# Pacing of the last two token groups' row dispatch on the GpSimd queue

A Trainium2 kernel in raw Bass, reviewed for correctness before it was run.

## The reference

~~~python
import numpy as np
import jax
import jax.numpy as jnp
def _softmax(x, axis=-1):
    return jax.nn.softmax(x, axis=axis)
def _gelu(x):
    return jax.nn.gelu(x, approximate=True)
def _silu(x):
    return jax.nn.silu(x)
def _sigmoid(x):
    return jax.nn.sigmoid(x)
def _layernorm(x, axis=-1, eps=1e-05):
    m = jnp.mean(x, axis=axis, keepdims=True)
    v = jnp.var(x, axis=axis, keepdims=True)
    return (x - m) / jnp.sqrt(v + eps)
def _scatter_add(tgt, idx, src, axis=0):
    return tgt.at[idx].add(src)
def _segment_sum(src, seg, n):
    return jax.ops.segment_sum(src, seg, n)
kernel_name = 'mk_flamingo_gated_d1_seqx_r8_34ac9a'
def setup_inputs(seed: int=0):
    np.random.seed(seed)
    _w = jnp.asarray
    def _rec_inputs():
        import jax
        import jax.numpy as jnp
        _rk = jax.random.key(seed)
        x = 0.0003765 + 1 * jax.random.normal(jax.random.fold_in(_rk, 1), (16, 128, 256), jnp.float32)
        _lenS = 128 - jax.random.randint(jax.random.fold_in(_rk, 7), (16,), 0, max(1, 128 // 4) + 1, jnp.int32)
        _lenS2 = 128 - jax.random.randint(jax.random.fold_in(_rk, 8), (16,), 0, max(1, 128 // 4) + 1, jnp.int32)
        _ctx_2048P = jax.random.normal(jax.random.fold_in(_rk, 11), (16, 16, 256), jnp.float32)
        _ctx_2048c = jax.random.dirichlet(jax.random.fold_in(_rk, 511), 0.3 * jnp.ones((16,), jnp.float32), (16, 128))
        _ctx_2048t = jnp.einsum('bsk,bkd->bsd', _ctx_2048c, _ctx_2048P)
        _ctx_2048t = _ctx_2048t * jax.lax.rsqrt(jnp.mean(jnp.square(_ctx_2048t)) + 1e-12) * 0.953939
        ctx_2048 = -0.000292821 + 1.00034 * (_ctx_2048t + 0.3 * jax.random.normal(jax.random.fold_in(_rk, 611), (16, 128, 256), jnp.float32))
        _g = jax.random.normal(jax.random.fold_in(_rk, 9001), (2, 1), jnp.float32)
        _g = jnp.sign(_g) * jnp.maximum(jnp.abs(_g), 1.0) + (_g == 0) * 1.0
        g_xattn = _g[0]
        g_ffn = _g[1]
        return (x, ctx_2048, g_xattn, g_ffn)
    x, ctx_2048, g_xattn, g_ffn = _rec_inputs()
    def _L0_xattn_setup():
        import jax, jax.numpy as jnp
        import numpy as np
        key = jax.random.key(seed)
        k1, k2, k3, k4, k5 = jax.random.split(key, 5)
        B, D_MODEL, L = (2, 128, 256)
        HEAD_DIM = 8
        H = D_MODEL // HEAD_DIM
        return {'k': jax.random.normal(k1, (B, D_MODEL, L), dtype=jnp.float32), 'v': jax.random.normal(k2, (B, D_MODEL, L), dtype=jnp.float32), 'q': jax.random.normal(k3, (B, D_MODEL, L), dtype=jnp.float32), 'ssm_kernel': jax.random.normal(k4, (H, L), dtype=jnp.float32), 'D': jax.random.normal(k5, (H,), dtype=jnp.float32), 'head_dim': HEAD_DIM}
    _L0_xattn_all = _L0_xattn_setup()
    _L0_xattn_in = {k: v for k, v in _L0_xattn_all.items() if k in ('ssm_kernel', 'D')}
    del _L0_xattn_all
    def _L0_ffn_setup():
        import jax, jax.numpy as jnp
        import numpy as np
        B, S, H = (2, 256, 256)
        E, K, F = (32, 4, 176)
        FS = 704
        EPS = 1e-06
        CAP = 128
        key = jax.random.key(seed)
        ks = jax.random.split(key, 10)
        s = 0.02
        return {'hidden_states': jax.random.normal(ks[0], (B, S, H), jnp.float32), 'w_norm': 1.0 + 0.02 * jax.random.normal(ks[1], (H,), jnp.float32), 'w_router': s * jax.random.normal(ks[2], (H, E), jnp.float32), 'w_gate': s * jax.random.normal(ks[3], (E, H, F), jnp.float32), 'w_up': s * jax.random.normal(ks[4], (E, H, F), jnp.float32), 'w_down': s * jax.random.normal(ks[5], (E, F, H), jnp.float32), 'sw_gate': s * jax.random.normal(ks[6], (H, FS), jnp.float32), 'sw_up': s * jax.random.normal(ks[7], (H, FS), jnp.float32), 'sw_down': s * jax.random.normal(ks[8], (FS, H), jnp.float32), 'w_shared_gate': s * jax.random.normal(ks[9], (H, 1), jnp.float32)}
    _L0_ffn_all = _L0_ffn_setup()
    _L0_ffn_in = {k: v for k, v in _L0_ffn_all.items() if k in ('w_norm', 'w_router', 'w_gate', 'w_up', 'w_down', 'sw_gate', 'sw_up', 'sw_down', 'w_shared_gate')}
    del _L0_ffn_all
    return {'x': x, 'ctx_2048': ctx_2048, 'g_xattn': g_xattn, 'g_ffn': g_ffn, 'L0_xattn_ssm_kernel': _L0_xattn_in['ssm_kernel'], 'L0_xattn_D': _L0_xattn_in['D'], 'L0_ffn_w_norm': _L0_ffn_in['w_norm'], 'L0_ffn_w_router': _L0_ffn_in['w_router'], 'L0_ffn_w_gate': _L0_ffn_in['w_gate'], 'L0_ffn_w_up': _L0_ffn_in['w_up'], 'L0_ffn_w_down': _L0_ffn_in['w_down'], 'L0_ffn_sw_gate': _L0_ffn_in['sw_gate'], 'L0_ffn_sw_up': _L0_ffn_in['sw_up'], 'L0_ffn_sw_down': _L0_ffn_in['sw_down'], 'L0_ffn_w_shared_gate': _L0_ffn_in['w_shared_gate']}
def reference(x, ctx_2048, g_xattn, g_ffn, L0_xattn_ssm_kernel, L0_xattn_D, L0_ffn_w_norm, L0_ffn_w_router, L0_ffn_w_gate, L0_ffn_w_up, L0_ffn_w_down, L0_ffn_sw_gate, L0_ffn_sw_up, L0_ffn_sw_down, L0_ffn_w_shared_gate):
    import jax
    import jax.numpy as jnp
    def _L0_xattn_ref(k, v, q, ssm_kernel, D, head_dim):
        import jax, jax.numpy as jnp
        import numpy as np
        B, HD, L = k.shape
        H = HD // head_dim
        fft_size = 2 * L
        k_ = k.reshape(B, H, head_dim, L)
        v_ = v.reshape(B, H, head_dim, L)
        q_ = q.reshape(B, H, head_dim, L)
        kv = jnp.einsum('bhil,bhjl->bijhl', k_, v_)
        kv_f = jnp.fft.rfft(kv, n=fft_size)
        kernel_f = jnp.fft.rfft(ssm_kernel, n=fft_size)
        y = jnp.fft.irfft(kv_f * kernel_f, n=fft_size)[..., :L]
        out = y + kv * D[None, None, None, :, None]
        out = jnp.einsum('bijhl,bhil->bjhl', out, q_)
        out = jnp.transpose(out, (0, 2, 1, 3)).reshape(B, H * head_dim, L)
        return out.astype(k.dtype)
    def _L0_ffn_ref(hidden_states, w_norm, w_router, w_gate, w_up, w_down, sw_gate, sw_up, sw_down, w_shared_gate):
        import jax, jax.numpy as jnp
        import numpy as np
        B, S, H = (2, 256, 256)
        E, K, F = (32, 4, 176)
        FS = 704
        EPS = 1e-06
        CAP = 128
        inp = hidden_states
        xf = inp.astype(jnp.float32)
        var = jnp.mean(xf * xf, axis=-1, keepdims=True)
        x = (w_norm * (xf * jax.lax.rsqrt(var + EPS))).astype(inp.dtype)
        Bq, Sq, Hq = x.shape
        x = x.reshape(-1, Hq)
        T = Bq * Sq
        logits = x @ w_router
        probs = jax.nn.softmax(logits.astype(jnp.float32), axis=-1)
        w_topk, sel = jax.lax.top_k(probs, K)
        w_topk = w_topk.astype(x.dtype)
        flat_e = sel.reshape(-1)
        order = jnp.argsort(flat_e)
        sorted_e = flat_e[order]
        counts = jnp.zeros((E,), jnp.int32).at[flat_e].add(1)
        starts = jnp.cumsum(counts) - counts
        pos = jnp.arange(T * K) - starts[sorted_e]
        tok = order // K
        valid = pos < CAP
        dest = jnp.where(valid, pos, CAP)
        buf = jnp.zeros((E, CAP + 1, Hq), x.dtype).at[sorted_e, dest].set(x[tok])
        buf = buf[:, :CAP]
        g = jnp.einsum('ech,ehf->ecf', buf, w_gate)
        u = jnp.einsum('ech,ehf->ecf', buf, w_up)
        y = jnp.einsum('ecf,efh->ech', jax.nn.silu(g) * u, w_down)
        wv = w_topk.reshape(-1)[order] * valid.astype(x.dtype)
        gath = y[sorted_e, jnp.minimum(pos, CAP - 1)]
        out = jnp.zeros((T, Hq), x.dtype).at[tok].add(gath * wv[:, None])
        sh = jax.nn.silu(x @ sw_gate) * (x @ sw_up) @ sw_down
        sh = jax.nn.sigmoid(x @ w_shared_gate) * sh
        out = out + sh
        return inp + out.reshape(Bq, Sq, Hq)
    x = x + jnp.tanh(g_xattn[0]) * _L0_xattn_ref(ctx_2048, ctx_2048, _layernorm(x, axis=-1), L0_xattn_ssm_kernel, L0_xattn_D, 8)
    x = x + jnp.tanh(g_ffn[0]) * _L0_ffn_ref(_layernorm(x, axis=-1), L0_ffn_w_norm, L0_ffn_w_router, L0_ffn_w_gate, L0_ffn_w_up, L0_ffn_w_down, L0_ffn_sw_gate, L0_ffn_sw_up, L0_ffn_sw_down, L0_ffn_w_shared_gate)
    return x
_drawn_inputs = setup_inputs
def setup_inputs(seed=0):
    import zlib
    import numpy as np
    out = dict(_drawn_inputs(seed))
    spreads = {}
    factors = {'L0_ffn_w_norm': 8.0,
     'L0_ffn_w_router': 8.0,
     'L0_ffn_w_gate': 8.0,
     'L0_ffn_w_up': 8.0,
     'L0_ffn_w_down': 8.0,
     'L0_ffn_sw_gate': 8.0,
     'L0_ffn_sw_up': 8.0,
     'L0_ffn_sw_down': 8.0,
     'L0_ffn_w_shared_gate': 8.0}
    for name, (base, spread) in spreads.items():
        noise = np.random.default_rng([zlib.crc32(name.encode()), seed]).standard_normal(out[name].shape)
        drawn = base * np.exp(spread * noise) if base else spread * noise
        out[name] = jnp.asarray(drawn.astype(out[name].dtype))
    for name, factor in factors.items():
        out[name] = (out[name] * factor).astype(out[name].dtype)
    return out
~~~

## The kernel before

This version passed the check below.

Parts that the change does not touch are left out, as marked.

~~~python
from contextlib import ExitStack
import concourse.bass as bass
from concourse import mybir
F32 = mybir.dt.float32
F32R = mybir.dt.float32r
BF16 = mybir.dt.bfloat16
U32 = mybir.dt.uint32
ALU = mybir.AluOpType
ACT = mybir.ActivationFunctionType
AX = mybir.AxisListType
P = 128
B, S, L = 16, 128, 256
HD = 8
H = S // HD
G, GB = 4, 4
NP_ = H // 2
E, K, F = 32, 4, 176
FC = F // 2
CAP = 128
FS = 704
NF = FS // P
FR = FS - NF * P
NJ = NF + 1
UNITS = NJ + GB
ROW = L + E + 1
NR = E + 1
ACCR = B * S + CAP
KPAD = 384
KVR = 8
HPART = (2, 2, 4, 8)
NPRE, NW, NX, NO = 5, 16, 8, 8
CLOSE, SOLO, OWN = 23, 26, 2
ADDED = E - OWN
OHN = 512
ONEHOT_AT = 28
LOAD2_AT, LOAD1_AT = 23, 26
ADD2_AT, ADD1_AT = 25, 28
FAR = 1.0e6
LN_EPS, RMS_EPS = 1e-5, 1e-6
UNIT_AT = {(1, 6): 0, (1, 7): 1,
           (2, 0): 2, (2, 1): 3, (2, 2): 4, (2, 3): 5, (2, 4): 6, (2, 5): 7, (2, 6): 8, (2, 7): 9,
           (3, 0): 10, (3, 1): 11, (3, 2): 12, (3, 3): 13, (3, 4): 14, (3, 5): 15, (3, 6): 16, (3, 7): 17}
LATE = 18
TWICE = range(20, 32)
WARM = 6
UNITS_EXPERT = range(32, 40)
UNIT_STEP = {25: (32,), 26: (33,), 27: (34,), 29: (35, 36, 37), 30: (38, 39)}
def flamingo_block(nc, x, ctx_in, g_xattn, g_ffn, ssm_kernel, ssm_D, w_norm, w_router, w_gate, w_up,
                   w_down, sw_gate, sw_up, sw_down, w_shared_gate, out):
    scratch_k = nc.dram_tensor("taps", [H, KPAD], F32).ap()
    buf = nc.dram_tensor("dispatched", [E * CAP, ROW], F32).ap()
    accs = [nc.dram_tensor(f"expert_sum{i}", [ACCR, L], F32).ap() for i in range(3)]
    with ExitStack() as stack:
        def sb(name, shape, dt=F32):
            return stack.enter_context(nc.sbuf_tensor(name, shape, dt))
        def ps(name, shape):
            return stack.enter_context(nc.psum_tensor(name, shape, F32))
        def sem(name):
            return stack.enter_context(nc.semaphore(name))
# ... lines 60 to 68 left out
        WGU, WD = 2 * 2 * F, 2 * L
        WSLOT = WGU + WD
# ... lines 71 to 73 left out
        with nc.sbuf_tensor("arena", [P, n_arena], F32) as arena:
# ... lines 75 to 80 left out
        TT = c[0].rearrange("m (h l) -> m h l", h=H)
# ... lines 82 to 84 left out
        Z = c[4].rearrange("l (a e j i) -> l a e j i", a=2, e=16, j=HD)
# ... lines 86 to 105 left out
        with nc.sbuf_tensor("shared", [P, sum(s_sizes)], F32) as shared:
            pass
        LO, HI = 0, 1
# ... lines 109 to 154 left out
        ex = sb("ex", [P, GB, E])
        esum = sb("esum", [P, GB])
        ez = sb("ez", [P, GB])
        sgf = sb("sgf", [P, G, GB])
        oh = sb("oh", [P, GB, K, E])
        M = sb("M", [P, GB, E], BF16)
        carry = sb("carry", [P, E])
        rk = sb("rk", [P, GB, E])
        ge = sb("ge", [P, GB, E])
        pk = sb("pk", [P, GB, K, E])
        dst = sb("dst", [P, GB, K])
        dsu = sb("dsu", [P, 2, GB * K], U32)
        ide = sb("ide", [P, NO], U32)
        Y = ps("Y", [P, 4, 512])
        pg = ps("pg", [P, 512])
        pu = ps("pu", [P, 512])
        pd = ps("pd", [P, 512])
        pm = ps("pm", [P, 512])
        first_banks = [pg, pu, pd, pm]
        def k_bank(g, b):
            return first_banks[b] if g == 0 else pd[:, 0:2 * P]
        def q_bank(g, b):
            return Y[:, b] if g == 0 else pd[:, 2 * P:4 * P]
        def late_bank(t, half):
            return pd if t == G - 1 and half else pm
        def in_y(n):
            return n in TWICE and (NJ * (n // UNITS) + n % UNITS) % 2 == 0
        def gate_out(n):
            return pd[:] if n == TWICE[-1] else Y[:, 0] if in_y(n) else pg[:]
        def up_out(n):
            return pm[:] if n == TWICE[-1] else Y[:, 1] if in_y(n) else pu[:]
        def down_out(n):
            b = n % UNITS - NJ
            return ((Y[:, 2], Y[:, 3], pu, pg)[b] if n in TWICE else (pu, pg)[b % 2])[:, 0:L]
        def own_out(i):
            return (Y[:, 2], Y[:, 0], Y[:, 1], pm, pu, pg, pd, Y[:, 3])[i][:, 0:2 * L]
        def gu_out(e):
            return Y[:, e % 2, 0:2 * F]
        def xt_out(e):
            return Y[:, 2, 0:2 * CAP]
        def at_out(e):
            return pm[0:FC, 0:2 * CAP]
        def y_out(e):
            return (pd[:], Y[:, 3])[e % 2][:, 0:L]
        names = """ker_in k_zero taps_ready taps_out gate_in wr_in wn_in wr_ready sw_in swd_in w_high w_low
            buf_init acc_init z_ready ident_ready consts out_done tanh_done
            stats_ready rq_ready nbq_ready q_ready k_tr q_tr k_evac q_evac kv_ready conv_done y_used o_ready
            oT_done x1_half x1_ready powed nb_ready coef_ready act_own xn_ready base_ready xn_tr xnT_f xnT_high xnT_low
            lg_done lg_ready nmx_ready topk_ready ix_done exp_done m_ready rank_done rank_used dst_ready rows_ready
            gate_done up_done silu_done act_ready down_done down_used dve pool
            e_tr e_xT e_gu e_silu e_act e_atr e_aT e_y e_yout sum2_used iota_ready onehot_done y_high y_low own_done fin_add""".split()
        s = {n: sem(n) for n in names}
        x_sem = [sem(f"x_in{g}") for g in range(G)]
        ctx_sem = [sem(f"ctx_in{i}") for i in range(GB)]
        disp_sem = [sem(f"dispatched{t}") for t in range(G)]
        hankel_sem = [sem(f"hankel_in{i}") for i in range(len(HPART))]
        gu_sem = [sem(f"gate_up_weights_in{i}") for i in range(NW)]
        wd_sem = [sem(f"down_weights_in{i}") for i in range(NW)]
        xe_sem = [sem(f"xe_in{i}") for i in range(NX)]
        add_sem = [sem(f"added{i}") for i in range(3)]
        FINE = (2, 1, 1)
        fin_sem = [[sem(f"sum{a}_in{i}") for i in range(FINE[a] * G)] for a in range(3)]
        def sum_of(e):
            if e < CLOSE:
                return e % 3
            return e % 2 if e < SOLO else 0
        def adds_before(e):
            return 16 * sum(sum_of(i) == sum_of(e) for i in range(e))
        def all_added(a):
            return 16 * sum(sum_of(e) == a for e in range(ADDED))
        def load_x(eng, g):
            eng.dma_start(x_sb[:, GB * g:GB * g + GB, :],
                          x[GB * g:GB * g + GB].rearrange("b s l -> s b l")).then_inc(x_sem[g], 16)
        def load_ctx(eng, t):
            eng.dma_start(ctx_st[:, t % GB, :], ctx_in[t]).then_inc(ctx_sem[t % GB], 16)
        block = stack.enter_context(nc.Block())
        @block.sync
        def _(sp):
            sp.dma_start(d_sb[:], ssm_D.rearrange("(h o) -> h o", o=1)).then_inc(s["ker_in"], 16)
            sp.dma_start(k_raw, ssm_kernel).then_inc(s["ker_in"], 16)
            sp.wait_ge(s["taps_ready"], 1)
            sp.dma_start(scratch_k, kp).then_inc(s["taps_out"], 16)
            load_x(sp, 1)
            sp.wait_ge(s["taps_out"], 16)
            for i, hn in enumerate(HPART):
                h0 = sum(HPART[:i])
                sp.dma_start(TT[:, h0:h0 + hn, :],
                             bass.AP(scratch_k.tensor, scratch_k.offset + h0 * KPAD, [[1, P], [KPAD, hn], [1, L]])
                             ).then_inc(hankel_sem[i], 16)
            def more_ctx(g):
                for t in range(GB * g, GB * g + GB):
                    sp.wait_ge(s["k_tr"], t - GB + 1)
                    load_ctx(sp, t)
            more_ctx(1)
            sp.dma_start(gates[:, 0:1], g_xattn.partition_broadcast(P)).then_inc(s["gate_in"], 16)
            sp.dma_start(gates[:, 1:2], g_ffn.partition_broadcast(P)).then_inc(s["gate_in"], 16)
            sp.dma_start(wr[:, :, 0:E], w_router.rearrange("(p c) e -> p c e", c=2)).then_inc(s["wr_in"], 16)
            sp.dma_start(wsg[:], w_shared_gate.rearrange("(p c) e -> p (c e)", c=2)).then_inc(s["wr_in"], 16)
            sp.dma_start(wn[:], w_norm.rearrange("(p c) -> p c", c=2)).then_inc(s["wn_in"], 16)
            load_x(sp, 2)
            for j, w in enumerate((sw_gate, sw_up)):
                w = w.rearrange("(p c) f -> p c f", c=2)
                rest = 2 * NF * P + j * FR
                sp.dma_start(swgu_raw[:, :, j * NF * P:(j + 1) * NF * P], w[:, :, 0:NF * P]).then_inc(s["sw_in"], 16)
                sp.dma_start(swgu_raw[:, :, rest:rest + FR], w[:, :, NF * P:]).then_inc(s["sw_in"], 16)
            more_ctx(2)
            load_x(sp, 3)
            sp.wait_ge(s["z_ready"], 1)
            sp.dma_start(buf.rearrange("(e p) r -> p e r", p=P),
                         zrow[:].rearrange("p (o r) -> p o r", o=1).broadcast_to([P, E, ROW])).then_inc(s["buf_init"], 16)
            sp.dma_start(swd[:, 0:NF, :], sw_down[0:NF * P, :].rearrange("(j p) l -> p j l", p=P)).then_inc(s["swd_in"], 16)
            sp.dma_start(swd[0:FR, NF, :], sw_down[NF * P:FS, :]).then_inc(s["swd_in"], 16)
            def weights(e):
                w = e % NW
                for j, src in enumerate((w_gate, w_up)):
                    sp.dma_start(wgu[w][:, j], src[e].rearrange("(p c) f -> p c f", c=2)).then_inc(gu_sem[w], 16)
                sp.dma_start(wd[w], w_down[e].rearrange("(p c) f -> p c f", c=2)).then_inc(wd_sem[w], 16)
            for a in accs:
                sp.dma_start(a.rearrange("(n p) l -> p n l", p=P),
                             zrow[:, 0:L].rearrange("p (o r) -> p o r", o=1).broadcast_to([P, ACCR // P, L])).then_inc(s["acc_init"], 16)
            for e in range(NPRE):
                weights(e)
            more_ctx(3)
            sp.wait_ge(s["conv_done"], NP_ * G)
            sp.wait_ge(s["o_ready"], NP_ * G)
            sp.wait_ge(s["oT_done"], 2 * G)
            for e in range(NPRE, NW):
                if e >= NPRE + 2:
                    sp.wait_ge(wd_sem[e - 2], 16)
                weights(e)
            def load_xe(e):
                sp.dma_start(xe[:, e % NX, :], buf[e * CAP:(e + 1) * CAP, :]).then_inc(xe_sem[e % NX], 16)
            for t in range(G):
                sp.wait_ge(disp_sem[t], 16 * GB * K)
            for e in range(NX):
                load_xe(e)
            def load_sum(a, i):
                if i == 0:
                    sp.wait_ge(add_sem[a], all_added(a))
                if a:
                    sp.wait_ge(s["e_y"], (0, LOAD1_AT, LOAD2_AT)[a] + i)
                elif i == 0:
                    sp.wait_ge(s["sum2_used"], 1)
                n = FINE[a] * G
                rows_ = B * S // n
                sp.dma_start(sums[a][:, i * B // n:(i + 1) * B // n], accs[a][i * rows_:(i + 1) * rows_, :].rearrange("(b p) l -> p b l", p=P)
                             ).then_inc(fin_sem[a][i], 16)
            PACE = [7 * j // 4 for j in range(E - NW)]
            for e in range(E):
                for j in range(E - NW):
                    if PACE[j] == e:
                        sp.wait_ge(s["e_y"], e + 1)
                        weights(j + NW)
                if e + NX < E:
                    sp.wait_ge(s["e_yout"], e + 1)
                    load_xe(e + NX)
                if LOAD2_AT <= e < LOAD2_AT + G:
                    load_sum(2, e - LOAD2_AT)
                if LOAD1_AT <= e < LOAD1_AT + G:
                    load_sum(1, e - LOAD1_AT)
            for i in range(2 * G):
                load_sum(0, i)
            sp.wait_ge(s["out_done"], 16 * 2 * G)
        @block.gpsimd
        def _(pool):
            n = [0]
            def link(ins):
                n[0] += 1
                ins.then_inc(s["pool"], 1)
                pool.wait_ge(s["pool"], n[0])
            pool.memset(kp[:, L:KPAD], 0.0).then_inc(s["k_zero"], 1)
            link(pool.memset(ident[:], 0.0))
            pool.affine_select(out=ident[:], in_=ident[:], compare_op=ALU.not_equal, fill=1.0, base=0,
                               pattern=[[-1, P]], channel_multiplier=1).then_inc(s["ident_ready"], 1)
            link(pool.memset(neg_half[:], -0.5))
            last_slot = pool.to_reg(E * CAP - 1)
            last_row = pool.to_reg(ACCR - 1)
            link(pool.memset(zrow[:], 0.0))
            link(pool.iota(ide[:, 0:1], pattern=[[0, 1]], base=B * S, channel_multiplier=1))
            pool.tensor_copy(zrow[:, ROW - 1:ROW], ide[:, 0:1]).then_inc(s["z_ready"], 1)
            def query_pow(g):
                pool.wait_ge(s["stats_ready"], g + 1)
                pool.tensor_tensor(rq[:], vq[:], neg_half[:, 0:GB], ALU.pow).then_inc(s["rq_ready"], 1)
            def products(g, p):
                pool.wait_ge(s["k_evac"], GB * (g + 1))
                if g:
                    pool.wait_ge(s["conv_done"], NP_ * (g - 1) + p + 1)
                k = kT[:, g % 2, p]
                o = kv[:, p % KVR].rearrange("m e (a r t) -> m e a r t", a=3, r=4)
                for blk, (lo, hi) in enumerate(((0, 0), (0, 4), (4, 4))):
                    i0 = k[:, :, lo:lo + 4].rearrange("m e (r t) -> m e r t", t=1).broadcast_to([P, 16, 4, 4])
                    i1 = k[:, :, hi:hi + 4].rearrange("m e (t r) -> m e t r", t=1).broadcast_to([P, 16, 4, 4])
                    ins = pool.tensor_tensor(o[:, :, blk], i0, i1, ALU.mult)
                ins.then_inc(s["kv_ready"], 1)
            def send(t, i):
                if i == 0:
                    pool.wait_ge(s["buf_init"], 16)
                    pool.wait_ge(s["dst_ready"], t + 1)
                    pool.wait_ge(s["rows_ready"], t + 1)
                    pool.wait_ge(s["xn_ready"], t + 1)
                for j in range(2 * i, 2 * i + 2):
                    pool.indirect_dma_start(buf, bass.IndirectOffsetOnAxis(ap=dsu[:, t % 2, j:j + 1], axis=0),
                                            rows[:, t % 2, j // K, :], None, bounds_check=last_slot, oob_is_err=False
                                            ).then_inc(disp_sem[t], 16)
            def token_pow(t):
                pool.wait_ge(s["x1_ready"], t + 1)
                pool.tensor_tensor(rs[:].rearrange("p a b -> p (a b)"), vs[:].rearrange("p a b -> p (a b)"), neg_half[:],
                                   ALU.pow).then_inc(s["powed"], 1)
            def xn_low(t, c):
                pool.wait_ge(s["xnT_high"], 2 * t + c + 1)
                pool.tensor_tensor(xnT[LO][:, t % 2, c], xnT_f[:, c], f32(xnT[HI][:, t % 2, c]), ALU.subtract
                                   ).then_inc(s["xnT_low"], 1)
            query_pow(0)
            products(0, 0)
            products(0, 1)
            link(pool.memset(ones[:], 1.0))
            link(pool.affine_select(out=tri[:], in_=ones[:], compare_op=ALU.is_gt, fill=0.0, base=0,
                                    pattern=[[1, P]], channel_multiplier=-1))
            query_pow(1)
            products(0, 2)
            link(pool.iota(iota_e[:], pattern=[[1, E]], base=0, channel_multiplier=0, allow_small_or_imprecise_dtypes=True))
            link(pool.iota(slot0[:], pattern=[[CAP, E]], base=0, channel_multiplier=0, allow_small_or_imprecise_dtypes=True))
            link(pool.iota(limit[:], pattern=[[CAP, E]], base=CAP, channel_multiplier=0, allow_small_or_imprecise_dtypes=True))
            link(pool.iota(tok[:], pattern=[[S, B]], base=0, channel_multiplier=1, allow_small_or_imprecise_dtypes=True))
            link(pool.tensor_copy(carry[:], slot0[:]))
            pool.sem_inc(s["consts"], 1)
            for p in range(3, NP_):
                products(0, p)
            for p in range(4):
                products(1, p)
            query_pow(2)
            for c in range(2):
                pool.wait_ge(s["w_high"], c + 1)
                for h in range(4):
                    cols = slice(h * FS // 2, (h + 1) * FS // 2)
                    ins = pool.tensor_tensor(swgu[LO][:, c, cols], swgu_raw[:, c, cols], f32(swgu[HI][:, c, cols]), ALU.subtract)
                ins.then_inc(s["w_low"], 1)
            for g in range(1, G):
                t = g - 1
                for p in range(NP_):
                    if g >= 2 and p < 7:
                        send(t - 1, p + 1)
                    if p < 4:
                        products(g, p + 4)
                    elif g + 1 < G:
                        products(g + 1, p - 4)
                    if p == 1:
                        token_pow(t)
                    if p == 6 and g + 2 < G:
                        query_pow(g + 2)
                    if p in (4, 5):
                        xn_low(t, p - 4)
                    if p == 7:
                        send(t, 0)
            for i in range(1, 3):
                send(G - 2, i)
            token_pow(G - 1)
            for i in range(3, 5):
                send(G - 2, i)
            for c in range(2):
                xn_low(G - 1, c)
            pool.wait_ge(s["lg_ready"], G)
            for i in range(5, 8):
                send(G - 2, i)
            for i in range(8):
                send(G - 1, i)
            pool.iota(iota_t, pattern=[[1, OHN]], base=0, channel_multiplier=0, allow_small_or_imprecise_dtypes=True
                      ).then_inc(s["iota_ready"], 1)
            pool.wait_ge(s["acc_init"], 48)
            for e in range(ADDED):
                a = sum_of(e)
                pool.wait_ge(s["e_yout"], e + 1)
                if adds_before(e):
                    pool.wait_ge(add_sem[a], adds_before(e))
                pool.indirect_dma_start(accs[a], bass.IndirectOffsetOnAxis(ap=ide[:, e % NO:e % NO + 1], axis=0),
                                        ye[:, e % NO, :], None, compute_op=ALU.add, bounds_check=last_row
                                        ).then_inc(add_sem[a], 16)
        @block.scalar
        def _(act_e):
            load_x(act_e, 0)
            for b in range(GB):
                load_ctx(act_e, b)
            def k_evac(g, b):
                act_e.wait_ge(s["k_tr"] if g == 0 else s["q_tr"], GB * g + b + 1)
                if g >= 2:
                    act_e.wait_ge(s["kv_ready"], NP_ * (g - 1))
                act_e.activation(kT[:, g % 2].rearrange("m p (c b h) i -> m c p b (h i)", c=2, b=GB)[:, :, :, b],
                                 k_bank(g, b)[:, 0:2 * P].rearrange("m (c p r) -> m c p r", c=2, p=NP_), ACT.Copy
                                 ).then_inc(s["k_evac"], 1)
            def q_evac(g, b):
                act_e.wait_ge(s["q_tr"], GB * g + b + 1)
                if g >= 2:
                    act_e.wait_ge(s["y_used"], NP_ * (g - 1))
                act_e.activation(qT[:, g % 2].rearrange("m p (h c b) i -> m c (p h) b i", c=2, b=GB)[:, :, :, b],
                                 q_bank(g, b)[:, 0:2 * P].rearrange("m (c h i) -> m c h i", c=2, i=HD), ACT.Copy
                                 ).then_inc(s["q_evac"], 1)
            def query(g, b):
                act_e.wait_ge(s["nbq_ready"], g)
                act_e.wait_ge(s["q_tr"], GB * (g - 1) + b + 1)
                act_e.activation(q_st[:, b].rearrange("p (c l) -> p c l", c=2)[:, :, ::-1],
                                 x_sb[:, GB * g + b].rearrange("p (c l) -> p c l", c=2), ACT.Identity,
                                 bias=nbq[:, g % 2, b:b + 1], scale=rqs[:, g % 2, b:b + 1]).then_inc(s["q_ready"], 1)
            n_own = [0]
            def own(ins):
                n_own[0] += 1
                ins.then_inc(s["act_own"], 1)
                act_e.wait_ge(s["act_own"], n_own[0])
            def q_stats(g):
                act_e.wait_ge(x_sem[g], 16)
                act_e.wait_ge(s["rq_ready"], g)
                act_e.wait_ge(s["q_tr"], GB * g)
                for b in range(GB):
                    ins = act_e.activation(q_st[:, b], x_sb[:, GB * g + b], ACT.Copy, accum_out=qsum[:, b:b + 1])
                own(ins)
                own(act_e.activation(nmq[:], qsum[:], ACT.Copy, scale=-1.0 / L))
                for b in range(GB):
                    ins = act_e.activation(q_st[:, b], x_sb[:, GB * g + b], ACT.Square, bias=nmq[:, b:b + 1], accum_out=qss[:, b:b + 1])
                own(ins)
                act_e.activation(vq[:], qss[:], ACT.Copy, scale=1.0 / L, bias=LN_EPS).then_inc(s["stats_ready"], 1)
            def q_coef(g):
                act_e.wait_ge(s["rq_ready"], g + 1)
                act_e.activation(rqs[:, g % 2], rq[:], ACT.Copy)
                for b in range(GB):
                    ins = act_e.activation(nbq[:, g % 2, b:b + 1], nmq[:, b:b + 1], ACT.Copy, scale=rq[:, b:b + 1])
                ins.then_inc(s["nbq_ready"], 1)
            def token_coef(t):
                act_e.wait_ge(s["powed"], t + 1)
                act_e.activation(ba[:], rs[:, 0], ACT.Copy, scale=tg[:, 1:2])
                own(act_e.activation(nm[:], mv[:, :, 0], ACT.Copy, scale=-1.0))
                for b in range(GB):
                    act_e.activation(bb[:, b:b + 1], nm[:, b:b + 1], ACT.Copy, scale=ba[:, b:b + 1])
                act_e.activation(ba1[:], ba[:], ACT.Copy, bias=1.0).then_inc(s["coef_ready"], 1)
            def silu(n):
                gs, j = n // UNITS, n % UNITS
                if j >= NJ:
                    return
                k = NJ * gs + j
                act_e.wait_ge(s["gate_done"], k + 1)
                if k >= 2:
                    act_e.wait_ge(s["act_ready"], k - 1)
                if j < NF:
                    ins = act_e.activation(silu_s[:, k % 2], gate_out(n), ACT.Silu)
                else:
                    ins = act_e.activation(silu_s[P - FR:P, k % 2], pg[0:FR, :], ACT.Silu)
                ins.then_inc(s["silu_done"], 1)
            def token_rows(t):
                act_e.wait_ge(s["nb_ready"], t + 1)
                if t >= 2:
                    act_e.wait_ge(disp_sem[t - 2], 16 * GB * K)
                if t == 0:
                    act_e.wait_ge(s["consts"], 1)
                for b in range(GB):
                    act_e.activation(rows[:, t % 2, b, 0:L], x_sb[:, GB * t + b], ACT.Identity,
                                           bias=nb1[:, b:b + 1], scale=rs[:, 1, b:b + 1])
                act_e.activation(rows[:, t % 2, :, L + E], tok[:, GB * t:GB * t + GB], ACT.Copy).then_inc(s["xn_ready"], 1)
            def xn_evac(t, c):
                act_e.wait_ge(s["xn_tr"], 2 * t + c + 1)
                if t:
                    act_e.wait_ge(s["lg_done"], t)
                    act_e.wait_ge(s["xnT_low"], 2 * t)
                act_e.activation(xnT_f[:, c], late_bank(t, c)[:], ACT.Copy, scale=wn[:, c:c + 1]).then_inc(s["xnT_f"], 1)
            def xn_high(t, c):
                act_e.wait_ge(s["xnT_f"], 2 * t + c + 1)
                if t >= 2:
                    act_e.wait_ge(s["gate_done"], NJ * (t - 1))
                act_e.activation(xnT[HI][:, t % 2, c], xnT_f[:, c], ACT.Copy).then_inc(s["xnT_high"], 1)
            def lg_copy(t):
                act_e.wait_ge(s["lg_done"], t + 1)
                if t:
                    act_e.wait_ge(s["topk_ready"], t)
                    act_e.wait_ge(s["ix_done"], t)
                act_e.activation(lg[:], pm[:, 0:GB * NR].rearrange("p (b n) -> p b n", b=GB), ACT.Copy).then_inc(s["lg_ready"], 1)
            def exps(t):
                act_e.wait_ge(s["topk_ready"], t + 1)
                act_e.activation(nmx[:], mx[:, :, 0], ACT.Copy, scale=-1.0).then_inc(s["nmx_ready"], 1)
                act_e.wait_ge(s["nmx_ready"], t + 1)
                for b in range(GB):
                    act_e.activation(ex[:, b, :], lg[:, b, 0:E], ACT.Exp, bias=nmx[:, b:b + 1], accum_out=esum[:, b:b + 1])
                own(act_e.activation(ez[:], lg[:, :, E], ACT.Exp, scale=-1.0))
                act_e.activation(ez[:], ez[:], ACT.Copy, bias=1.0).then_inc(s["exp_done"], 1)
            def base_rows(t):
                act_e.wait_ge(s["coef_ready"], t + 1)
                act_e.wait_ge(s["xn_ready"], t + 1)
                for b in range(GB):
                    xb = x_sb[:, GB * t + b]
                    ins = act_e.activation(xb, xb, ACT.Identity, bias=bb[:, b:b + 1], scale=ba1[:, b:b + 1])
                ins.then_inc(s["base_ready"], 1)
            for b in range(GB):
                k_evac(0, b)
            for b in range(GB):
                q_evac(0, b)
            for b in range(GB):
                query(1, b)
            for b in range(GB):
                k_evac(1, b)
                q_evac(1, b)
            act_e.wait_ge(s["gate_in"], 32)
            act_e.activation(tg[:], gates[:], ACT.Tanh).then_inc(s["tanh_done"], 1)
            act_e.wait_ge(s["wr_in"], 32)
            act_e.activation(wr[:, :, E], wsg[:], ACT.Copy).then_inc(s["wr_ready"], 1)
            act_e.wait_ge(s["wn_in"], 16)
# ... lines 556 to 561 left out
            for g in range(1, G):
                t = g - 1
                for p in range(NP_):
                    if p < 4 and g + 1 < G:
                        k_evac(g + 1, p)
                        q_evac(g + 1, p)
                        if p < 3:
                            query(g + 1, p + 1)
                    if p == 7 and g + 2 < G:
                        q_coef(g + 2)
                        query(g + 2, 0)
                    if p == 2:
                        token_rows(t)
                    if p == 3:
                        xn_evac(t, 0)
                    if (g, p) in UNIT_AT and p != 4:
                        silu(UNIT_AT[g, p])
                    if p == 3:
# ... lines 580 to 641 left out
        def _(dve):
# ... lines 643 to 722 left out
            def x1(t, half):
                dve.wait_ge(s["oT_done"], 2 * t + half + 1)
                if t == 0 and half == 0:
                    dve.wait_ge(s["tanh_done"], 1)
                o = late_bank(t, half)[:].rearrange("p (b c l) -> p b c l", b=2, c=2)
# ... lines 728 to 771 left out
            def top_masks(t):
                if t:
                    dve.wait_ge(s["rank_done"], t)
                with nc.allow_low_precision(reason="sums of zeros and at most one 1"):
                    dve.tensor_reduce(M[:], oh[:].rearrange("p b k e -> p b e k"), AX.X, ALU.add).then_inc(s["m_ready"], 1)
            def token_gates(t):
                dve.wait_ge(s["exp_done"], t + 1)
                if t >= 2:
                    dve.wait_ge(disp_sem[t - 2], 16 * GB * K)
                k = mark(dve.reciprocal(esum[:], esum[:]))
                j = mark(dve.reciprocal(ez[:], ez[:]))
# ... lines 783 to 788 left out
            def token_slots(t):
# ... lines 790 to 797 left out
                if t >= 2:
                    dve.wait_ge(disp_sem[t - 2], 16 * GB * K)
                dve.tensor_copy(dsu[:, t % 2], dst[:].rearrange("p b k -> p (b k)")).then_inc(s["dst_ready"], 1)
            for p in range(NP_):
# ... lines 802 to 868 left out
            def onehot_part(i, k):
                if i == 0 and k == 0:
                    dve.wait_ge(s["iota_ready"], 1)
                if k == 0:
# ... lines 873 to 933 left out
        def _(pe):
# ... lines 935 to 946 left out
            def conv(g, p):
# ... lines 948 to 953 left out
                for hh in range(2):
                    h = 2 * p + hh
                    for i in range(len(HPART)):
                        if g == 0 and h == sum(HPART[:i]):
                            pe.wait_ge(hankel_sem[i], 16)
                    yv = Y[:, 2 * (p % 2) + hh, :].rearrange("l (c b n) -> l c b n", c=2, b=GB)[:, :, :, 0:48]
# ... lines 960 to 964 left out
            PARTS = ((HI, HI), (HI, LO), (LO, HI))
# ... lines 966 to 972 left out
            def gate(gs, j):
                n, k = UNITS * gs + j, NJ * gs + j
                if j == 0:
                    pe.wait_ge(s["w_low"], 2)
                    pe.wait_ge(s["xnT_low"], 2 * gs + 2)
                    if gs and not in_y(n):
                        pe.wait_ge(s["down_used"], GB * gs)
                if n == TWICE[0]:
# ... lines 981 to 983 left out
                elif n in TWICE:
                    pe.wait_ge(s["silu_done"], k - 1)
                    if not in_y(n) and j == 1:
                        pe.wait_ge(s["down_used"], GB * gs)
                elif k:
# ... lines 989 to 1002 left out
            def down(gs, b):
                n = UNITS * gs + NJ + b
                if b == 0:
                    pe.wait_ge(s["swd_in"], 32)
                    pe.wait_ge(s["act_ready"], NJ * gs + NJ - 1)
                if b >= 2 and n not in TWICE:
                    pe.wait_ge(s["down_used"], GB * gs + b - 1)
                for j in range(NJ):
                    if b == 0 and j == NJ - 1:
                        pe.wait_ge(s["act_ready"], NJ * gs + NJ)
                    w = min(P, FS - j * P)
# ... lines 1014 to 1022 left out
            def out_tr(t, half):
                pe.wait_ge(s["o_ready"], NP_ * t + NP_)
                if half and late_bank(t, half) is pm:
                    pe.wait_ge(s["x1_half"], 2 * t + 1)
                if t and half == 0:
                    pe.wait_ge(s["rank_used"], t)
                for i in range(2):
# ... lines 1030 to 1033 left out
            def xn_transposes(t, c):
                pe.wait_ge(s["xn_ready"], t + 1)
                if c and late_bank(t, c) is pm:
                    pe.wait_ge(s["xnT_f"], 2 * t + 1)
                for b in range(GB):
# ... lines 1039 to 1072 left out
            for g in range(1, G):
                t = g - 1
                for p in range(NP_):
# ... lines 1076 to 1079 left out
                    if p == 0:
                        out_tr(t, 0)
                    if p < 4 and g + 1 < G:
                        k_tr(g + 1, p)
                        q_tr(g + 1, p)
# ... lines 1085 to 1161 left out
            def own(i, b, e):
                for part in (HI, LO):
                    ins = pe.matmul(own_out(i)[:, b * L:(b + 1) * L], onehot[:, e, (2 * i + b) * S:(2 * i + b + 1) * S],
                                    y_split[part][:, e], start=(e == 0 and part == HI), stop=(e == OWN - 1 and part == LO))
                return ins
            pe.wait_ge(s["down_used"], GB * G)
# ... lines 1168 to 1170 left out
            EARLY = 6
# ... lines 1172 to 1181 left out
_INS = ['x', 'ctx_2048', 'g_xattn', 'g_ffn', 'L0_xattn_ssm_kernel', 'L0_xattn_D', 'L0_ffn_w_norm', 'L0_ffn_w_router',
        'L0_ffn_w_gate', 'L0_ffn_w_up', 'L0_ffn_w_down', 'L0_ffn_sw_gate', 'L0_ffn_sw_up', 'L0_ffn_sw_down',
        'L0_ffn_w_shared_gate']
def kernel(**inputs):
# ... lines 1186 to 1191 left out
    for name in _INS:
        a = _np.ascontiguousarray(inputs[name])
        arrays[f"in_{name}_dram"] = a
        args.append(nc.dram_tensor(f"in_{name}_dram", a.shape, _mybir.dt.from_np(a.dtype), kind="ExternalInput").ap())
    args.append(nc.dram_tensor("out_0_dram", (B, S, L), F32, kind="ExternalOutput").ap())
# ... lines 1197 to 1200 left out
~~~

## The change

Each token group sends its normalised rows to the expert buffer with sixteen indirect DMAs, issued two at a time by `send(t, i)`. For the last two groups these sends run nearly back to back after the main loop. The change makes the GpSimd queue wait, from the third pair on, until the count of the pair before the previous one has arrived, so only a few scatters are outstanding at once. Data, indices and the final completion counts stay as they were.

~~~diff
--- before.py
+++ after.py
@@ -351,8 +351,10 @@
                     pool.wait_ge(s["buf_init"], 16)
                     pool.wait_ge(s["dst_ready"], t + 1)
                     pool.wait_ge(s["rows_ready"], t + 1)
                     pool.wait_ge(s["xn_ready"], t + 1)
+                if t >= G - 2 and i >= 2:
+                    pool.wait_ge(disp_sem[t], 32 * (i - 1))
                 for j in range(2 * i, 2 * i + 2):
                     pool.indirect_dma_start(buf, bass.IndirectOffsetOnAxis(ap=dsu[:, t % 2, j:j + 1], axis=0),
                                             rows[:, t % 2, j // K, :], None, bounds_check=last_slot, oob_is_err=False
                                             ).then_inc(disp_sem[t], 16)
~~~

## The check

The check is the build for the chip, then a run in the instruction-level simulator with its race detector on. The run must end, and the outputs must be finite and agree with the reference within bounds. The ways it can end:

A. it passes
B. a data race: two accesses to the same memory (SBUF, PSUM or DRAM) that nothing orders, a PSUM bank conflict among them
C. a semaphore race: a wait that different increments can meet, or an increment or clear that is not ordered with a wait and can change what the wait sees
D. deadlock or hang: instructions wait on each other for ever, whether the build finds the cycle, the simulator stops, or the run times out
E. NaN or inf turns up in an output or on the way
F. wrong values: finite, but they differ from the reference by more than the check allows
G. a read of memory that was never written or still holds another tile's data, or an access out of bounds
H. the build refuses the kernel: no space, an operand or instruction that the hardware rules do not allow, or a check of the builder such as low-precision accumulation
I. the chip stops the program with an error

## The review, before the run

The change adds one wait in `send`: `pool.wait_ge(disp_sem[t], 32 * (i - 1))`, for `t` in {2, 3} and `i` from 2 to 7. No buffer, index or instruction operand changes, so the risk lies in what the wait means and whether it can be met.

**Counts and deadlock.** Each `send(t, i)` issues DMAs `2i` and `2i+1`, each with `.then_inc(disp_sem[t], 16)`. Before the wait of trip `i`, `2i` DMAs have been issued, worth `32*i`. The wait asks for `32*(i-1)`: 32 of 64 at `i=2`, 64 of 96 at `i=3`, up to 192 of 224 at `i=7`. The target is always below what has been issued, and the issued DMAs depend on nothing later in the GpSimd stream. The wait therefore ends on every trip. `send(2, 0)` is issued at `g=3, p=7`, and the other sends of both groups follow in order, so no trip runs early. Delaying `token_pow(3)` and `xn_low(3, c)` closes no cycle, because the scatters do not need them.

**Final waits.** SyncE waits `16 * GB * K` = 256 on each `disp_sem[t]`, which is all sixteen DMAs. The reuse waits in `token_rows`, `token_gates` and `token_slots` name `disp_sem[t - 2]`, that is groups 0 and 1, also at the full 256. These are unchanged and sound.

**Which increments meet the new wait.** This place deserves the least trust. At `i=2`, DMAs 0, 1, 2 and 3 are all issued on one semaphore, and nothing has waited between them. The wait for 32 is meant to say that DMAs 0 and 1 have landed. It can equally be met by 2 and 3, by 0 and 2, or by part counts from all four.

The Trainium skill's page "DMA: Bandwidth & Descriptors" says a DMA's sixteen increments come from engines that finish independently. It also says that two in-flight DMAs sharing a semaphore can satisfy an intermediate count before the earlier one has landed. Issuing both from GpSimd does not order their completions.

The same holds at `i=3`: the target is 64, 96 have been issued, and the earlier ambiguous wait has ordered none of the six. Every one of the six trips for each of the two groups has this form.

**What the rest of the kernel does.** The visible DMA waits avoid this form.
- `fin_sem` has one semaphore for each piece of each sum, though the pieces leave from one queue.
- `hankel_sem`, `x_sem` and `ctx_sem` are split by part, group and slot.
- `wn_in` is separate from `wr_in`.
- `disp_sem` is split by group and waited on only at its full total.
- `add_sem[a]` is shared by many DMAs, but `adds_before(e)` counts every earlier add to that accumulator, so no earlier one is in flight when the next is issued.

The new line is the only visible DMA wait on a partial count with other increments of the same semaphore outstanding. A full wait of `32 * i` would not have this fault.

**Does data depend on it?** No. `rows` and `dsu` for groups 2 and 3 are not rewritten afterwards, and the `buf` readers wait for 256. An early release only loosens the pacing, so wrong values, a stale read or a data race do not follow. A detector that judges semaphores by which increments can meet a wait still objects, whatever the wait protects.

**Checked and safe.** The first-trip waits on `buf_init`, `dst_ready`, `rows_ready` and `xn_ready` are kept. `t` and `i` are Python integers, so the condition is resolved at build. No space, dtype, PSUM bank or numeric is touched. For `t` 0 and 1 the code is identical.

The remaining doubt is whether the detector treats DMAs of the one GpSimd queue as completing in order. If it does, the version passes.

Chances: A 0.17, B 0.02, C 0.76, D 0.02, E 0.00, F 0.01, G 0.01, H 0.01, I 0.00.

Forecast: C

## The result

The version failed with a semaphore race.

~~~text
SemaphoreRace: Pool (I-588) waits for semaphore $189 dispatched2 >= 32, which can be met by Pool (I-583) (incremented it to 16), Pool (I-584) (incremented it to 32) and also by Pool (I-585) (incremented it to 48), Pool (I-586) (incremented it to 64): on hardware the wait may pass after either.
~~~

## The repair

A later version passed the same check. Against the failing version:

~~~diff
--- before.py
+++ after.py
@@ -346,20 +346,20 @@
                     i1 = k[:, :, hi:hi + 4].rearrange("m e (t r) -> m e t r", t=1).broadcast_to([P, 16, 4, 4])
                     ins = pool.tensor_tensor(o[:, :, blk], i0, i1, ALU.mult)
                 ins.then_inc(s["kv_ready"], 1)
             def send(t, i):
                 if i == 0:
                     pool.wait_ge(s["buf_init"], 16)
                     pool.wait_ge(s["dst_ready"], t + 1)
                     pool.wait_ge(s["rows_ready"], t + 1)
                     pool.wait_ge(s["xn_ready"], t + 1)
-                if t >= G - 2 and i >= 2:
-                    pool.wait_ge(disp_sem[t], 32 * (i - 1))
+                if t == G - 1 and i == GB:
+                    pool.wait_ge(disp_sem[t], 32 * i)
                 for j in range(2 * i, 2 * i + 2):
                     pool.indirect_dma_start(buf, bass.IndirectOffsetOnAxis(ap=dsu[:, t % 2, j:j + 1], axis=0),
                                             rows[:, t % 2, j // K, :], None, bounds_check=last_slot, oob_is_err=False
                                             ).then_inc(disp_sem[t], 16)
             def token_pow(t):
                 pool.wait_ge(s["x1_ready"], t + 1)
                 pool.tensor_tensor(rs[:].rearrange("p a b -> p (a b)"), vs[:].rearrange("p a b -> p (a b)"), neg_half[:],
                                    ALU.pow).then_inc(s["powed"], 1)
             def xn_low(t, c):
~~~

## Why

The fault is in these two added lines of `send`:

`if t >= G - 2 and i >= 2:`
`pool.wait_ge(disp_sem[t], 32 * (i - 1))`

Each call `send(t, i)` starts two indirect DMAs, and each of them carries `.then_inc(disp_sem[t], 16)`. When trip `i` reaches the new wait, `2*i` DMAs have been issued on `disp_sem[t]`, worth `32*i`. The wait asks for `32*(i-1)`, which is one pair less than has been issued.

The first case is `t = 2`, `i = 2`. DMAs 0 and 1 left in `send(2, 0)`, and DMAs 2 and 3 in `send(2, 1)`. No wait on `dispatched2` stands between them. In issue order they bring the semaphore to 16, 32, 48 and 64.

These are the four increments the tool lists, I-583 to I-586. The wait for 32 is meant for the first two. The last two add 32 as well, so they can meet it in place of the first two. That is the message.

The same shape recurs on every trip that reaches the new wait: 64 of 96 at `i = 3`, up to 192 of 224 at `i = 7`, for both `t = 2` and `t = 3`. That makes twelve such waits. The tool reported the first, so the others rest on the arithmetic.

The repair replaces both lines with one wait, reached only at `t == G - 1 and i == GB`, that is at `t = 3`, `i = 4`. It asks for `32 * i` = 128. By then `send(3, 0)` to `send(3, 3)` have issued eight DMAs, worth exactly 128. All eight must finish, and the queue issues no ninth before the wait passes. No other set of increments can meet the wait.

This cures the race and does not merely silence the check, because the value waited for now equals everything issued. The change from `32 * (i - 1)` to `32 * i` does it for the wait that remains. The narrower condition removes the other eleven waits altogether, which also ends their ambiguity.

The repair also alters the pacing. Group 2's sixteen scatters are no longer held back by their own completion count, and group 3 drains once, halfway.

The smallest change that keeps a wait on each of those trips would be `32 * i` under the old condition (not run). From the third pair on, it drains everything issued before the next pair. Keeping two pairs in flight could use separate semaphores for even and odd pairs, with the final waits adjusted (not run).

The runs do not settle why the repair kept a wait only at that one place, nor how the variants compare in time.

## On a chip

The ambiguity is real on a chip: the Trainium skill's page "DMA: Bandwidth & Descriptors" says that the engines of a DMA finish independently and that a later DMA's increments can fill an intermediate count on a shared semaphore. In the code shown, though, no data hangs on this wait: the readers of `buf` wait for all 256, and no line shown rewrites the `rows` and `dsu` of groups 2 and 3. The visible harm would therefore be only that the wait does not establish that the older pair has landed; no chip run is shown.

## The review in hindsight

The review was right on the letter and on the line. The deciding step was to count what had been issued against what was asked: "At `i=2`, DMAs 0, 1, 2 and 3 are all issued on one semaphore, and nothing has waited between them." The tool names the same wait for 32 and the same four increments.

It also kept two questions apart that are easily merged. It found that no data depends on the wait, so it gave a data race and wrong values almost no chance, and still held that the wait itself would be refused.

Its one open doubt was whether DMAs of the single GpSimd queue count as completing in order. The run closed that: all four increments come from Pool, and the tool still lets the later pair meet the wait. Its remark that "A full wait of `32 * i` would not have this fault" agrees with the value the repair uses.

## What to carry to other kernels

When a change throttles DMAs by waiting on their completion semaphore, write down the total issued before the wait and the value waited for. If the wait asks for less than the total, and no wait has ordered the later DMAs after the earlier ones, later DMAs can stand in for earlier ones, even when all come from one queue. Wait for everything issued so far, and check that no queue issues more on that semaphore until the wait passes, or give each in-flight slot its own semaphore. A wait that guards no data is judged by the same rule.
